# A change to a kernel

A Trainium2 kernel in raw Bass. Each change is traced through the code before it is run; then its result is given, and at the end why.

## The inputs

From the reference program:

~~~python
kernel_name = 'mk_xattn_ffn_d2_seqx_r8_8654d5'
~~~

The reference program's inputs, by name, type and shape:

~~~text
x: float32 [32, 64, 256]
ctx_2048: float32 [32, 64, 256]
L0_xattn_w: float32 [256]
L0_xattn_u: float32 [256]
L0_ffn_w1: float32 [704, 256]
L0_ffn_w2: float32 [256, 704]
L0_ffn_w3: float32 [704, 256]
L1_xattn_ln_w: float32 [256]
L1_xattn_ln_b: float32 [256]
L1_xattn_wq: float32 [2048, 256]
L1_xattn_wq_scale: float32 []
L1_xattn_q_in_scale: float32 [256]
L1_xattn_wqx: float32 [2048, 256]
L1_xattn_wqx_scale: float32 []
L1_xattn_qx_in_scale: float32 [256]
L1_xattn_wk: float32 [1024, 256]
L1_xattn_wk_scale: float32 []
L1_xattn_k_in_scale: float32 [256]
L1_xattn_wv: float32 [1024, 256]
L1_xattn_wv_scale: float32 []
L1_xattn_v_in_scale: float32 [256]
L1_xattn_w_kv_x: float32 [2048, 256]
L1_xattn_qln_w: float32 [128]
L1_xattn_qln_b: float32 [128]
L1_xattn_kln_w: float32 [128]
L1_xattn_kln_b: float32 [128]
L1_xattn_qxln_w: float32 [128]
L1_xattn_qxln_b: float32 [128]
L1_xattn_kxln_w: float32 [128]
L1_xattn_kxln_b: float32 [128]
L1_xattn_wproj: float32 [256, 4096]
L1_xattn_proj_w_scale: float32 []
L1_xattn_proj_in_scale: float32 []
L1_xattn_proj_smooth: float32 [4096]
L1_ffn_router_w: float32 [8, 256]
L1_ffn_w1: float32 [1024, 256]
L1_ffn_b1: float32 [1024]
L1_ffn_w2: float32 [256, 1024]
L1_ffn_b2: float32 [256]
~~~

## The kernel

This version passes the check below. Parts that the changes do not touch are left out, as marked.

~~~python
from contextlib import ExitStack
import concourse.bass as bass
from concourse import mybir
F32 = mybir.dt.float32
F32R = mybir.dt.float32r
BF16 = mybir.dt.bfloat16
F16 = mybir.dt.float16
U16 = mybir.dt.uint16
U32 = mybir.dt.uint32
ALU = mybir.AluOpType
ACT = mybir.ActivationFunctionType
AX = mybir.AxisListType
P = 128
B, S, C = 32, 64, 256
TOK = B * S
NT = TOK // P
KC = C // P
HID = 704
NH, G, D = 16, 8, 128
HPG = NH // G
E, CAP, FF = 8, 64, 1024
LN_EPS = 1e-5
QUANT_EPS = 1e-5
FP8_MAX = 448.0
ROUND32 = 1.5 * 2.0 ** 23
NEG_BIG = -1e38
LN_EXP_SET = "natural_log_exp_and_others"
PARAM_COLS = {}
# ... lines 29 to 33 left out
N_PARAM = sum(n for _, n in PARAM_COLS.values())
class Chain:
    def __init__(self, eng, sem):
        self.eng, self.sem, self.base, self.n = eng, sem, 0, 0
    def on(self, eng):
        self.eng = eng
        return self
    def at(self, base):
        self.base, self.n = base, 0
    def mark(self, ins):
        ins.then_inc(self.sem, 1)
        self.n += 1
    def settle(self):
        self.eng.wait_ge(self.sem, self.base + self.n)
# ... lines 48 to 50 left out
class StageSems:
    def __init__(self, nc, spent=None):
        self.nc, self.spent, self.made = nc, spent, []
# ... lines 54 to 68 left out
def build_program(nc, x, ctxT, params, w1T, w3T, w2T, wqT, wkT, wvT, wqxT, wkvxT, wprojT, routerT,
                  fw1T, fw2T, fb2, out):
    ctx = ExitStack()
    with ctx:
        def sb(name, shape, dt=F32, stack=ctx):
            return stack.enter_context(nc.sbuf_tensor(name, shape, dt))
        def sem(name):
            return ctx.enter_context(nc.semaphore(name))
        x_res = sb("x_res", [P, NT, C])
        par = sb("par", [P, N_PARAM])
        ident = sb("ident", [P, P])
        ones = sb("ones", [P, P])
        stat6 = sb("stat6", [P, NT, 6])
        mean = sb("mean", [P, NT])
        var, var0 = sb("var", [P, NT]), sb("var0", [P, NT])
        rstd = sb("rstd", [P, NT])
# ... lines 85 to 88 left out
        def col(name, i=0, n=1):
            at, _ = PARAM_COLS[name]
# ... lines 91 to 123 left out
    chain(nc.vector.tensor_scalar(k["mean"][:], c[:], 0.5, None, ALU.mult))
# ... lines 125 to 129 left out
    nc.scalar.activation(dst, tmp, ACT.Exp, scale=-0.5).then_inc(rs_ready, 1)
HC = -(-HID // P)
TAIL = HID - (HC - 1) * P
def ternary_weights(k, room, stack):
    n13, n2 = KC * HID, HC * C
    return dict(raw13=[room[:, n * n13:(n + 1) * n13].rearrange("p (h n) -> p h n", h=KC) for n in range(2)],
                raw2=room[:, 2 * n13:2 * n13 + n2].rearrange("p (a n) -> p a n", a=HC),
                asum=stack.enter_context(k["nc"].sbuf_tensor("asum", [P, 8], F32)),
                arrived=[k["sem"](f"tw_arrived{i}") for i in range(2)])
def load_ternary_weights(sp, tw, w1T, w3T, w2T):
    for raw, w in zip(tw["raw13"], (w1T, w3T)):
        sp.dma_start(raw, w.rearrange("(h p) n -> p h n", p=P)).then_inc(tw["arrived"][0], 16)
    full = (HC - 1) * P
    sp.dma_start(tw["raw2"][:, 0:HC - 1, :], w2T[0:full, :].rearrange("(a p) n -> p a n", p=P)
                 ).then_inc(tw["arrived"][1], 16)
    sp.dma_start(tw["raw2"][0:TAIL, HC - 1, :], w2T[full:HID, :]).then_inc(tw["arrived"][1], 16)
def sum_ternary_weights(act, nc, tw, unused, chain):
# ... lines 147 to 150 left out
    for i, part in enumerate(parts):
        if i in (0, 2 * KC):
            act.wait_ge(tw["arrived"][i // (2 * KC)], 32)
        rows, n = part.shape
# ... lines 155 to 168 left out
def wkv_stage(k, x, ctxT, params, ternary_w, aw, source):
    nc, sem, x_res, col, ident = k["nc"], k["stage_sem"], k["x_res"], k["col"], k["ident"]
    NG = 4
    BG = B // NG
    GT = NT // NG
    W = BG * S
    PAIRS = NT // 2
    with ExitStack() as own:
        def sb(name, shape, dt=F32):
            return own.enter_context(nc.sbuf_tensor(name, shape, dt))
        def psum(name, shape, dt=F32):
            return own.enter_context(nc.psum_tensor(name, shape, dt))
        z = sb("wkv_z", [P, NT, C])
        vT = sb("vT", [P, KC, B, S])
        nmr = sb("wkv_nmr", [P, NT])
        steps = sb("wkv_steps", [P, S])
        small = [sb(f"wkv_small{i}", [P, KC]) for i in range(5)]
# ... lines 186 to 201 left out
        nmr_ready, z_ready, z_dve, tab_ready = sem("wkv_nmr"), sem("wkv_z_ready"), sem("wkv_z_dve"), sem("wkv_tab")
# ... lines 203 to 205 left out
        nd_done, rcp_ready, y_ready, x_added = sem("wkv_nd"), sem("wkv_rcp"), sem("wkv_y_ready"), sem("wkv_x_added")
        with nc.Block() as block:
            @block.sync
            def _(sp):
                xr = x.rearrange("(j p) c -> p j c", p=P)
                for i in range(4):
                    sp.dma_start(x_res[:, 4 * i:4 * i + 4, :], xr[:, 4 * i:4 * i + 4, :]).then_inc(x_in[i], 16)
                    if i == 0:
                        sp.dma_start(k["par"][:], params).then_inc(par_in, 16)
# ... lines 215 to 220 left out
            def _(pool):
                nc.gpsimd.memset(ident[:], 0.0).then_inc(consts, 1)
# ... lines 223 to 227 left out
                nc.gpsimd.tensor_copy(identr[:], ident[:]).then_inc(consts, 1)
# ... lines 229 to 238 left out
            def _(dve):
# ... lines 240 to 262 left out
                nc.vector.tensor_tensor(tabp[1][:], tab[:], tabp[0][:].bitcast(F32), ALU.subtract).then_inc(tab_ready, 1)
# ... lines 264 to 266 left out
                nc.vector.scalar_tensor_tensor(nmr[:], k["mean"][:], -1.0, k["rstd"][:], ALU.mult, ALU.mult
                                               ).then_inc(nmr_ready, 1)
                for j in range(GT):
                    nc.vector.tensor_scalar(z[:, j, :], x_res[:, j, :], k["mean"][:, j:j + 1],
                                            k["rstd"][:, j:j + 1], ALU.subtract, ALU.mult).then_inc(z_dve, 1)
# ... lines 272 to 297 left out
                def tail(g):
# ... lines 299 to 310 left out
                    for m in pairs:
                        nc.vector.tensor_tensor(flat2(t_s[m % 2][:]), num_ps[m % 2][:], flat2(d[m % 2][:]), ALU.mult
                                                ).then_inc(y_ready, 1)
                    for m in pairs:
                        dve.wait_ge(y_ready, m + 1)
                        xt = x_res[:, 2 * m:2 * m + 2, :]
                        nc.vector.tensor_tensor(xt, xt, t_s[m % 2][:], ALU.subtract).then_inc(x_added, 1)
                    for m in pairs:
                        dve.wait_ge(x_added, m + 1)
# ... lines 320 to 328 left out
            def _(act):
# ... lines 330 to 333 left out
                def normalised(g):
                    act.wait_ge(nmr_ready, 1)
                    for j in range(GT * g, GT * (g + 1)):
                        nc.scalar.activation(z[:, j, :], x_res[:, j, :], ACT.Identity, scale=k["rstd"][:, j:j + 1],
                                             bias=nmr[:, j:j + 1]).then_inc(z_ready, 1)
# ... lines 339 to 351 left out
                def guess_rcp(g):
                    for m in range(GT // 2 * g, GT // 2 * (g + 1)):
                        act.wait_ge(nd_done, m + 1)
                        if m >= 2:
                            act.wait_ge(y_ready, m - 1)
                        dm = d[m % 2][:].rearrange("p j c -> p (j c)")
                        chain(nc.scalar.activation(dm, den_ps[m % 2][:], ACT.Ln))
                        nc.scalar.activation(dm, dm, ACT.Exp, scale=-1.0).then_inc(rcp_ready, 1)
# ... lines 360 to 375 left out
            def _(pe):
                def exponents(n):
                    g, h = divmod(n, KC)
                    for a, ps, freed in ((0, e_ps[n % 2], E_ready), (1, r_ps[n % 2], R_ready)):
# ... lines 380 to 385 left out
                        for j in range(GT):
                            last = nc.tensor.matmul(ps[:, j * P:(j + 1) * P], z[:, GT * g + j, h * P:(h + 1) * P],
                                                    ident[:], start=False, stop=(j == GT - 1), is_transpose=True)
                        last.then_inc((e_done, r_done)[a], 1)
                def sums(m):
                    g, at = divmod(m, GT // 2)
                    if m >= 2:
                        pe.wait_ge(y_ready, m - 1)
                    b = g % 2
                    for ps, state, now in ((den_ps[m % 2], q_s[b], R[b]), (num_ps[m % 2], p_s[b], Rv[b])):
                        for j in range(2):
                            for h in range(KC):
                                t0 = (2 * at + j) * P
                                for part in (state, now):
                                    last = nc.tensor.matmul(
                                        ps[:, (2 * j + h) * P:(2 * j + h + 1) * P],
                                        part[h][:].rearrange("p b s -> p (b s)")[:, t0:t0 + P], ident[:],
                                        start=(part is state), stop=(part is now), is_transpose=True)
                    last.then_inc(nd_done, 1)
                pe.wait_ge(consts, 4)
                pe.wait_ge(tab_ready, 1)
                pe.wait_ge(z_dve, GT)
                for g in range(NG):
                    if g:
                        pe.wait_ge(z_ready, GT * g)
                    exponents(2 * g)
                    exponents(2 * g + 1)
                    if g:
                        pe.wait_ge(pq_ready, 4 * g)
                        pe.wait_ge(Rv_ready, 2 * g)
                        for m in range(GT // 2 * (g - 1), GT // 2 * g):
                            sums(m)
                pe.wait_ge(pq_ready, 4 * NG)
# ... lines 419 to 449 stand in the diff
N_PHASES = 4
QC, KVC, PR = NH * D // 2, G * D // 2, NH // 2
N_HEADS = KC * (QC + KVC) // D
PIECE = C
def weight_set(k, stack, i):
    def pair(name, shape):
        return [stack.enter_context(k["nc"].sbuf_tensor(f"{name}{i}{p}", shape, F32R)) for p in range(2)]
    return dict(q=pair("wq", [P, KC, QC]), k=pair("wk", [P, KC, KVC]), v=pair("wv", [P, KC, KVC]),
                p=pair("wp", [P, PR, C]))
def attention_weights(k, stack, work):
    nc, sem = k["nc"], k["sem"]
    return dict(
        first_raw=work,
        sums=stack.enter_context(nc.sbuf_tensor("w_sums", [P, N_HEADS], F32)),
        scales=stack.enter_context(nc.sbuf_tensor("w_scales", [P, 4 * KC], F32)),
        arrived={part: sem(f"w_arrived_{part}") for part in "qkvp"}, scales_ready=sem("w_scales_ready"),
        sums_ready=sem("w_sums_ready"), scaled=sem("w_scaled"), centred=sem("w_centred"), upper=sem("w_upper"),
        lower=sem("w_lower"), head_scaled=sem("w_head_scaled"), head_sum=sem("w_head_sum"),
        head_centred=sem("w_head_centred"), piece_upper=sem("w_piece_upper"), piece_lower=sem("w_piece_lower"))
def phase_sources(wqT, wkT, wvT, wqxT, wkvxT, wprojT):
    def cols(w, at, n):
        return w[:, at:at + n].rearrange("(h p) n -> p h n", p=P)
    def rows(phase):
        return wprojT[phase * QC:(phase + 1) * QC, :].rearrange("(a p) n -> p a n", p=P)
    return [dict(q=cols(wqT, i * QC, QC), k=cols(wkT, i * KVC, KVC), v=cols(wvT, i * KVC, KVC), p=rows(i))
            for i in range(2)] + [
        dict(q=cols(wqxT, i * QC, QC), k=cols(wkvxT, i * KVC, KVC), v=cols(wkvxT, G * D + i * KVC, KVC), p=rows(2 + i))
        for i in range(2)]
def raw_views(work):
    kv = work[1][:].rearrange("p (c h n) -> p c h n", c=2, h=KC)
    return dict(q=work[2][:].rearrange("p (h n) -> p h n", h=KC), k=kv[:, 0], v=kv[:, 1],
                p=work[0][:].rearrange("p (a n) -> p a n", a=PR))
def load_weights(sp, aw, raw, source, parts):
    for part in parts:
        sp.dma_start(raw[part], source[part]).then_inc(aw["arrived"][part], 16)
def scale_col(aw, kind, h):
    return aw["scales"][:, kind * KC + h:kind * KC + h + 1]
def first_views(aw):
    return raw_views(aw["first_raw"])
def first_heads_act(act, nc, aw, first, last):
    raw = first_views(aw)
    for i in range(first, last):
        head = Head(aw, raw, 0, i)
        if head.first:
            act.wait_ge(aw["scales_ready"], 4)
            act.wait_ge(aw["arrived"][head.part], 16)
        nc.scalar.activation(head.w, head.w, ACT.Copy, scale=head.scale, accum_out=head.sum).then_inc(aw["scaled"], 1)
def first_scales_pool(nc, aw, col):
# ... lines 498 to 519 stand in the diff
             for at in range(0, n, LOWER_COLS)]
    def __init__(self, aw, c):
        self.part, at = self.PARTS[c]
        self.raw, self.upper, self.lower = (
            t.rearrange("p a n -> p (a n)")[:, at:at + LOWER_COLS]
            for t in (first_views(aw)[self.part], *(t[:] for t in aw["sets"][0][self.part])))
        first = (at + (KC * QC if self.part == "k" else 0)) // D
        self.sums = aw["sums"][:, first:first + LOWER_COLS // D] if self.part in "qk" else None
class Head:
    def __init__(self, aw, raw, phase, i):
        self.part, per = ("q", QC // D) if i < KC * QC // D else ("k", KVC // D)
        h, a = divmod(i if self.part == "q" else i - KC * QC // D, per)
        self.of = lambda t: t[:, h, a * D:(a + 1) * D]
        self.w = self.of(raw[self.part])
        self.sum = aw["sums"][:, i:i + 1]
        self.first = h == 0 and a == 0
        kind = {"q": 0, "k": 1}[self.part] if phase < 2 else {"q": 3, "k": None}[self.part]
        self.scale = 1.0 if kind is None else scale_col(aw, kind, h)
        self.count = N_HEADS * (phase - 1) + i + 1
N_PIECES = KC * (QC + 2 * KVC) // PIECE + PR
class Piece:
    def __init__(self, aw, raw, sets, phase, m):
        self.first = False
        for self.part, n in (("v", KC * KVC // PIECE), ("p", PR), ("q", KC * QC // PIECE), ("k", KC * KVC // PIECE)):
            if m < n:
                break
            m -= n
        self.first = m == 0
        if self.part == "p":
            at = (slice(None), m, slice(None))
        else:
            h, c = divmod(m, n // KC)
            at = (slice(None), h, slice(c * PIECE, (c + 1) * PIECE))
        self.raw = raw[self.part][at]
# ... lines 554 to 565 stand in the diff
        def psum(name, shape, dt=F32):
            return own.enter_context(nc.psum_tensor(name, shape, dt))
        raw13, raw2, asum = (k["tw"][n] for n in ("raw13", "raw2", "asum"))
        w13q = [sb(f"w{n}q", [P, KC, HID], BF16) for n in (1, 3)]
        w2q = sb("w2q", [P, HC, C], BF16)
        ws = sb("ws", [P, 4])
        iws = sb("iws", [P, 4])
        z = sb("tf_z", [P, NT, C])
        rounding = sb("tf_rounding", [P, 2])
# ... lines 575 to 614 stand in the diff
                dve_mean_var(k, chain, var_ready)
                dve.wait_ge(wsum_ready, 1)
                chain(nc.vector.tensor_reduce(ws[:, 0:3], y_ps[:, 0:6].rearrange("p (a b) -> p a b", b=2), AX.X,
                                              ALU.add))
                chain(nc.vector.tensor_tensor(ws[:, 2:3], y_ps[:, 6:7], ws[:, 2:3], ALU.add))
                chain(nc.vector.tensor_scalar(ws[:, 0:3], ws[:, 0:3], 1.0 / (HID * C), QUANT_EPS, ALU.mult, ALU.max))
                nc.vector.reciprocal(iws[:, 0:3], ws[:, 0:3]).then_inc(iws_ready, 1)
# ... lines 622 to 631 stand in the diff
                    nc.vector.tensor_scalar(dst, raw, -1.0, None, ALU.max).then_inc(w_ready, 1)
# ... lines 633 to 765 stand in the diff
                            m = min(P, HID - a * P)
# ... lines 767 to 773 stand in the diff
    chain(nc.vector.tensor_scalar(m, m, 2.0 ** -6, 1.5 * 2.0 ** 4, ALU.max, ALU.mult))
    chain(nc.vector.tensor_tensor(y, y, m, ALU.add))
    chain.mark(nc.vector.tensor_tensor(out, y, m, ALU.subtract))
def ln_quant_stage(k, xq8, aw, source):
    nc, sem, x_res, ident, col = k["nc"], k["stage_sem"], k["x_res"], k["ident"], k["col"]
    GT = 4
    NG = NT // GT
    W = GT * P
    with ExitStack() as own:
        def sb(name, shape, dt=F32):
            return own.enter_context(nc.sbuf_tensor(name, shape, dt))
        zs = sb("lq_z", [P, NT, C])
        def z(j):
            return zs[:, j, :]
        lnT = [sb(f"lnT{i}", [P, KC, W]) for i in range(2)]
        y = [sb(f"lq_y{i}", [P, 4 * KC, W], BF16) for i in range(2)]
# ... lines 790 to 796 left out
        z_ready, zT_ready, y_ready, xq_ready = sem("lq_z_ready"), sem("lq_zT_ready"), sem("lq_y_ready"), sem("lq_xq_ready")
# ... lines 798 to 801 left out
        with nc.Block() as block:
            @block.vector
            def _(dve):
                chain = k["dve_chain"].on(dve)
                nc.vector.reciprocal(inv[:], col("sq", 0, 4 * KC)).then_inc(inv_ready, 1)
# ... lines 807 to 819 left out
                chain(nc.vector.tensor_tensor(k["rstd"][:], k["rstd"][:], k["st"][1][:], ALU.mult))
                for j in range(NT):
                    nc.vector.tensor_scalar(z(j), x_res[:, j, :], k["mean"][:, j:j + 1],
                                            k["rstd"][:, j:j + 1], ALU.subtract, ALU.mult).then_inc(z_ready, 1)
                for g in range(NG):
                    dve.wait_ge(y_ready, 8 * g + 8)
                    fp8_rounding(chain, nc, y[g % 2][:], m[:], xq8[:, :, g * W:(g + 1) * W])
                    chain.settle()
                    nc.vector.memset(k["st"][1][:, 0:1], 0.0).then_inc(xq_ready, 1)
# ... lines 829 to 834 left out
            def _(pool):
                nc.gpsimd.tensor_scalar(minus_ident[:], ident[:], -1.0, None, ALU.mult).then_inc(ident_ready, 1)
            @block.tensor
            def _(pe):
# ... lines 839 to 848 left out
                for n in range(NG * KC):
                    g, h = divmod(n, KC)
                    pe.wait_ge(z_ready, GT * g + GT)
# ... lines 852 to 859 left out
            def _(act):
                chain = k["act_chain"].on(act)
                nc.scalar.preload_act_table_set(LN_EXP_SET)
                def lowers(first, last):
                    for c in range(first, last):
                        act.wait_ge(w_done, c + 1)
                        w = FirstLower(aw, c)
                        if w.sums is None:
                            nc.scalar.activation(w.lower, w_ps[c % 2][:], ACT.Copy).then_inc(w_taken, 1)
                            continue
                        for a in range(LOWER_COLS // D):
                            cols = slice(a * D, (a + 1) * D)
                            last_head = nc.scalar.activation(w.lower[:, cols], w_ps[c % 2][:, cols], ACT.Identity,
                                                             bias=w.sums[:, a:a + 1])
# ... lines 874 to 879 left out
                for g in range(NG):
                    for h in range(KC):
                        n = g * KC + h
                        act.wait_ge(zT_ready, n + 1)
                        nc.scalar.activation(lnT[g % 2][:, h, :], zT_ps[n % 4][:], ACT.Identity, scale=col("ln_w", h),
                                             bias=col("ln_b", h)).then_inc(lnT_ready, 1)
                    act.wait_ge(lnT_ready, KC * (g + 1))
                    if g >= 2:
                        act.wait_ge(xq_ready, g - 1)
                    for q in range(4):
                        for h in range(KC):
                            a = q * KC + h
                            nc.scalar.activation(y[g % 2][:, a, :], lnT[g % 2][:, h, :], ACT.Copy,
                                                 scale=inv[:, a:a + 1]).then_inc(y_ready, 1)
# ... lines 894 to 898 left out
class At:
    def __init__(self, n):
        self.n, self.live = n, 0 <= n < UNITS
        self.phase, self.o = divmod(n, PER_PHASE)
        self.cross = self.phase >= N_PHASES // 2
        self.half = n % 2
        self.turn = n // 2
        self.tile = self.turn % NT
        self.first_head = self.phase * PR + self.half * HU
    def count(self, per=1, more=None):
        return self.n * per + (per if more is None else more)
    def before(self, units, per=1):
        return None if self.n < units else (self.n - units + 1) * per
def attention_stage(k, xq8, aw, work, sources, ctxT):
    nc, sem, x_res, ident, col = k["nc"], k["sem"], k["x_res"], k["ident"], k["col"]
# ... lines 914 to 916 left out
    scale = 1.0 / root
    with ExitStack() as own:
        def sb(nm, shape, dt=F32):
            return own.enter_context(nc.sbuf_tensor(f"a_{nm}", shape, dt))
        def psum(nm, shape, dt=F32):
            return own.enter_context(nc.psum_tensor(f"a_{nm}", shape, dt))
# ... lines 923 to 925 left out
        sets = aw["sets"] + [weight_set(k, own, 1)]
# ... lines 927 to 957 left out
        sums_ready = sg("sums_ready")
# ... lines 959 to 964 left out
        y_ready, cat_ready, pj_done, x_added = sg("y_ready"), sg("cat_ready"), sg("pj_done"), sg("x_added")
# ... lines 966 to 980 left out
        with nc.Block() as block:
# ... lines 982 to 1000 left out
            def _(pool):
# ... lines 1002 to 1004 left out
                def convert(turn, third):
                    tile, par = turn % NT, turn % 2
# ... lines 1007 to 1016 left out
                    if 2 in third:
                        pool.wait_ge(ctx_in[par], 16 * (cross // 2 + 1))
                        nc.gpsimd.tensor_copy(ctx_p[par][0][:], ctx_t[par][:]).then_inc(ctx_upper, 1)
                        pool.wait_ge(ctx_upper, cross + 1)
                        nc.gpsimd.tensor_tensor(ctx_p[par][1][:], ctx_t[par][:], ctx_p[par][0][:].bitcast(F32),
                                                ALU.subtract).then_inc(ctx_ready, 1)
                convert(0, (0, 1, 2))
                for s in range(UNITS + 4):
                    u, norm, soft, out8 = At(s), At(s - 1), At(s - 3), At(s - 4)
                    if norm.live:
                        pool.wait_ge(sums_ready, norm.count())
                        wait_unit(pool, kn_ready, norm.before(1))
                        nc.gpsimd.tensor_tensor(r6[:], v6[:], minus_half[:], ALU.pow).then_inc(r_ready, 1)
                    if soft.live:
                        pool.wait_ge(rsum_ready, soft.count())
                        pool.wait_ge(exp_ready, soft.count(4))
                        wait_unit(pool, pt_done, soft.before(1))
# ... lines 1034 to 1043 left out
                    if out8.live:
                        pool.wait_ge(cadd_ready, out8.count())
                        wait_unit(pool, pj_done, out8.before(2))
                        nc.gpsimd.tensor_tensor(cat[out8.n % 2][:], tb[:], mb[:], ALU.subtract).then_inc(cat_ready, 1)
# ... lines 1048 to 1053 left out
            def _(dve):
# ... lines 1055 to 1065 left out
                def step(s):
# ... lines 1067 to 1131 left out
                    if pj.live and pj.n % 4 == 3:
                        dve.wait_ge(pj_done, pj.count())
                        xt = x_res[:, pj.tile - 1:pj.tile + 1, :]
# ... lines 1135 to 1157 left out
            def _(act):
                nc.scalar.preload_act_table_set(LN_EXP_SET)
                act.wait_ge(prep.sem, own_consts)
                def step(s):
                    u, sm, pv = (At(s - b) for b in (0, 2, 3))
                    if pv.live:
# ... lines 1164 to 1166 left out
                        for a in range(4):
                            nc.scalar.activation(pe_s[:, a * S:(a + 1) * S], sc_ps[:, a * S:(a + 1) * S], ACT.Exp,
                                                 bias=nmax[:, a:a + 1], accum_out=psum_s[:, a:a + 1]
# ... lines 1170 to 1180 left out
                    if sm.live:
                        act.wait_ge(t_done, sm.count())
                        nc.scalar.activation(kT[:], kT_ps, ACT.Identity, scale=kln_w[:, i:i + 1],
                                             bias=col(f"k{pre}ln_b")).then_inc(kT_ready, 1)
# ... lines 1185 to 1215 left out
            def _(pe):
# ... lines 1217 to 1224 left out
                def step(s):
# ... lines 1226 to 1234 left out
                    if pv.live:
                        pe.wait_ge(pT_ready, pv.count())
                        pe.wait_ge(qn_ready, min(pv.n + 3, UNITS))
                        for g in range(GU):
                            for b in range(2):
                                rows = slice(b * S, (b + 1) * S)
# ... lines 1241 to 1313 left out
def routed_ffn_stage(k, routerT, fw1T, fw2T, fb2, out):
    nc, sem, x_res, ident, col = k["nc"], k["sem"], k["x_res"], k["ident"], k["col"]
# ... lines 1316 to 1320 left out
    with ExitStack() as own:
        def sb(name, shape, dt=F32):
            return own.enter_context(nc.sbuf_tensor(name, shape, dt))
        def psum(name, shape, dt=F32):
            return own.enter_context(nc.psum_tensor(name, shape, dt))
        z = sb("rf_z", [P, NT, C])
        zT = [sb(f"rf_zT{i}", [P, 2 * KC * P]) for i in range(2)]
        raw = [sb(f"rf_raw{i}", [P, KC * FF]) for i in range(2)]
# ... lines 1329 to 1361 left out
        y_ps = [psum(f"rf_y_ps{i}", [P, 512]) for i in range(2)]
# ... lines 1363 to 1368 left out
        z_ready, zTt_ready, zT_ready = sem("rf_z_ready"), sem("rf_zTt_ready"), sem("rf_zT_ready")
# ... lines 1370 to 1378 left out
        y_ready, yo_ready = sem("rf_y_ready"), sem("rf_yo_ready")
# ... lines 1380 to 1442 left out
                    nc.vector.tensor_scalar(z[:, j, :], x_res[:, j, :], k["mean"][:, j:j + 1],
                                            k["rstd"][:, j:j + 1], ALU.subtract, ALU.mult).then_inc(z_ready, 1)
# ... lines 1445 to 1681 left out
~~~

## The check

Each version is built for the chip and then run in the instruction-level simulator with its race detector on. The run must end, and the outputs must be finite and agree with the reference within bounds. A version can fail by a data race, a semaphore race, a deadlock, NaN or inf, wrong values, a read of memory that it has not written, or a refusal by the build. The simulator fills memory that was never written with NaN and refuses most reads of bytes that still belong to an earlier tile. The race detector takes semaphore waits and drains, with what follows from them, as order. Queue order serves between TensorE's matmuls and transposes, except in the row-tile case below; on another engine it does not order a compute instruction's write after an earlier compute instruction's read, whatever the distance. It also counts as data races, when nothing orders them, two engines on one PSUM bank and 32-partition quadrant, reads included; two matmuls from different row tiles of one tiling mode into one bank and quadrant; and two Pool instructions in which different Q7 cores both read or both write the same 16 partitions, the cores being counted from each operand's start partition. A wait on an engine's compute instruction covers its earlier compute instructions. Most reads of SBUF or PSUM bytes last written under another tensor's name are refused, padding included.

## Change 1, to the kernel above

~~~diff
--- before.py
+++ after.py
@@ -419,31 +419,6 @@
                 pe.wait_ge(Rv_ready, 2 * NG)
                 for m in range(GT // 2 * (NG - 1), GT // 2 * NG):
                     sums(m)
-def pipeline(eng, step, rounds, width, lag, peel_last=False, peel=1):
-    for i in range(peel):
-        for o in range(width):
-            step(i, o)
-    with eng.Fori(peel, rounds - peel_last) as i:
-        for o in range(width):
-            step(i, o)
-    if peel_last:
-        for o in range(width):
-            step(rounds - 1, o)
-    for o in range(lag):
-        step(rounds, o)
-class Unit:
-    def __init__(self, i, o, width, rounds, back=0):
-        static = isinstance(i, int)
-        self.n = width * i + o - back
-        self.o = (o - back) % width
-        self.live = not static or 0 <= self.n < width * rounds
-        self.static = static
-    def count(self, per=1, more=0):
-        return self.n * per + more
-    def before(self, units, per=1):
-        if self.static and self.n < units:
-            return None
-        return (self.n - units + 1) * per
 def wait_unit(eng, sem, value):
     if value is not None:
         eng.wait_ge(sem, value)
@@ -498,22 +473,28 @@
     for n, (scales, wscale) in enumerate((("sq", "wq_s"), ("sk", "wk_s"), ("sv", "wv_s"), ("sqx", "wqx_s"))):
         nc.gpsimd.tensor_scalar(aw["scales"][:, n * KC:(n + 1) * KC], col(scales, 0, KC), col(wscale), None,
                                 ALU.mult).then_inc(aw["scales_ready"], 1)
-def first_uppers_act(act, nc, aw):
+def first_values_act(act, nc, aw):
+    v = raw_views(aw["first_raw"])["v"]
+    act.wait_ge(aw["arrived"]["v"], 16)
+    for h in range(KC):
+        nc.scalar.activation(v[:, h, :], v[:, h, :], ACT.Copy, scale=scale_col(aw, 2, h)).then_inc(aw["scaled"], 1)
+def first_uppers_act(act, nc, aw, s):
     raw = first_views(aw)
-    for h in range(KC):
-        if h == 0:
-            act.wait_ge(aw["arrived"]["v"], 16)
-        v = raw["v"][:, h, :]
-        nc.scalar.activation(v, v, ACT.Copy, scale=scale_col(aw, 2, h)).then_inc(aw["scaled"], 1)
-    act.wait_ge(aw["sums_ready"], 1)
-    for i in range(N_HEADS):
+    if s == 0:
+        act.wait_ge(aw["sums_ready"], 1)
+    for i in range(2 * s, min(2 * s + 2, N_HEADS)):
         head = Head(aw, raw, 0, i)
         nc.scalar.activation(head.of(aw["sets"][0][head.part][0][:]), head.w, ACT.Identity, bias=head.sum
                              ).then_inc(aw["upper"], 1)
-    act.wait_ge(aw["arrived"]["p"], 16)
-    act.wait_ge(aw["scaled"], N_HEADS + KC)
-    for part in "vp":
-        nc.scalar.activation(aw["sets"][0][part][0][:], raw[part], ACT.Copy).then_inc(aw["upper"], 1)
+    if s == 1:
+        act.wait_ge(aw["arrived"]["p"], 16)
+        act.wait_ge(aw["scaled"], N_HEADS + KC)
+    if 1 <= s <= 4:
+        rows = slice((s - 1) * PR // 4, s * PR // 4)
+        nc.scalar.activation(aw["sets"][0]["p"][0][:, rows, :], raw["p"][:, rows, :], ACT.Copy).then_inc(aw["upper"], 1)
+    if 5 <= s <= 6:
+        nc.scalar.activation(aw["sets"][0]["v"][0][:, s - 5, :], raw["v"][:, s - 5, :], ACT.Copy
+                             ).then_inc(aw["upper"], 1)
 LOWER_COLS = 512
 class FirstLower:
     PARTS = [(part, at) for part, n in (("q", KC * QC), ("k", KC * KVC), ("v", KC * KVC), ("p", PR * C))
@@ -554,12 +535,18 @@
         self.upper, self.lower = (t[at] for t in sets[phase % 2][self.part])
         self.scale = scale_col(aw, 2, h) if self.part == "v" and phase < 2 else None
 FIRST_HEAD_AT, FIRST_UPPER_AT, FIRST_LOWER_AT = 1, 5, 6
+class Tile:
+    def __init__(self, n, of=NT):
+        self.n, self.live = n, 0 <= n < of
+    def count(self, per=1, more=None):
+        return self.n * per + (per if more is None else more)
+    def before(self, tiles, per=1):
+        return None if self.n < tiles else (self.n - tiles + 1) * per
 def ternary_ffn_stage(k, aw):
     nc, sem, x_res, ident = k["nc"], k["stage_sem"], k["x_res"], k["ident"]
     BANK = 512
     HH = HID // 2
-    WIDTH = 4
-    ROUNDS = NT // WIDTH
+    Z_ACT = 7
     with ExitStack() as own:
         def sb(name, shape, dt=F32):
             return own.enter_context(nc.sbuf_tensor(name, shape, dt))
@@ -575,40 +562,45 @@
         amax = sb("tf_amax", [P, NT])
         qs = sb("tf_qs", [P, NT])
         tsc = sb("tf_tsc", [P, NT, 2])
-        cur = [sb(f"tf_cur{i}", [P, 2]) for i in range(4)]
-        xq = [sb(f"tf_xq{i}", [P, C], BF16) for i in range(2)]
+        nmr = sb("tf_nmr", [P, NT])
+        zr = [sb(f"tf_zr{i}", [P, C]) for i in range(2)]
         xqT = [sb(f"tf_xqT{i}", [P, C], BF16) for i in range(2)]
         gate = sb("tf_gate", [P, HID])
-        hm = sb("tf_hm", [P, HID])
-        hr = sb("tf_hr", [P, HID])
-        hq = [sb(f"tf_hq{i}", [P, HID], BF16) for i in range(2)]
+        hms = [sb(f"tf_hm{i}", [P, HID]) for i in range(2)]
+        hr = [sb(f"tf_hr{i}", [P, HID]) for i in range(2)]
         hqT = [sb(f"tf_hqT{i}", [P, HC * P], BF16) for i in range(2)]
-        small = sb("tf_small", [P, 4])
+        small = [sb(f"tf_small{i}", [P, 4]) for i in range(2)]
         gam = [sb(f"tf_gam{i}", [P, 1]) for i in range(4)]
-        identb = sb("identb", [P, P], BF16)
-        xT_ps = psum("tf_xT_ps", [P, 2 * BANK], BF16)
+        xT_ps = psum("tf_xT_ps", [P, BANK])
         h1_ps = [psum(f"h1_ps{i}", [P, BANK]) for i in range(2)]
         h3_ps = [psum(f"h3_ps{i}", [P, BANK]) for i in range(2)]
-        hT_ps = psum("hT_ps", [P, 2 * BANK], BF16)
+        hT_ps = psum("hT_ps", [P, 2 * BANK])
         y_ps = psum("tf_y_ps", [P, BANK])
-        idb_ready, wsum_ready, w_ready = sem("idb_ready"), sem("wsum_ready"), sem("tf_w_ready")
+        consts_ready, wsum_ready, w_ready = sem("tf_consts_ready"), sem("wsum_ready"), sem("tf_w_ready")
+        nmr_ready, z_ready, qs_ready = sem("tf_nmr_ready"), sem("tf_z_ready"), sem("tf_qs_ready")
         var_ready, rs_ready = k["ln_var_ready"], k["ln_rs_ready"]
         unit_done, iws_ready, rounded = sem("tf_unit_done"), sem("tf_iws_ready"), sem("tf_rounded")
-        xq_ready, xT_ready, xqT_ready = sem("tf_xq_ready"), sem("tf_xT_ready"), sem("tf_xqT_ready")
+        zr_ready, xT_ready, xqT_ready = sem("tf_zr_ready"), sem("tf_xT_ready"), sem("tf_xqT_ready")
+        top_ready, gam_ready = sem("tf_top_ready"), sem("tf_gam_ready")
         h_ready, gate_ready, hm_ready = sem("tf_h_ready"), sem("tf_gate_ready"), sem("tf_hm_ready")
-        hq_ready, hT_ready, hqT_ready = sem("tf_hq_ready"), sem("tf_hT_ready"), sem("tf_hqT_ready")
+        hr_ready, hT_ready, hqT_ready = sem("tf_hr_ready"), sem("tf_hT_ready"), sem("tf_hqT_ready")
         y_ready, x_added = sem("tf_y_ready"), sem("tf_x_added")
         with nc.Block() as block:
             @block.sync
             def _(sp):                sem.clear_spent(sp)
             @block.gpsimd
             def _(pool):
-                nc.gpsimd.tensor_copy(identb[:], ident[:]).then_inc(idb_ready, 1)
-                nc.gpsimd.memset(rounding[:, 0:1], ROUND32).then_inc(idb_ready, 1)
-                nc.gpsimd.memset(rounding[:, 1:2], -ROUND32).then_inc(idb_ready, 1)
+                nc.gpsimd.memset(rounding[:, 0:1], ROUND32).then_inc(consts_ready, 1)
+                nc.gpsimd.memset(rounding[:, 1:2], -ROUND32).then_inc(consts_ready, 1)
                 pool.wait_ge(aw["scaled"], N_HEADS)
                 nc.gpsimd.tensor_scalar(aw["sums"][:], aw["sums"][:], -1.0 / D, None, ALU.mult
                                         ).then_inc(aw["sums_ready"], 1)
+                for n in range(NT):
+                    pool.wait_ge(top_ready, n + 1)
+                    if n >= 4:
+                        pool.wait_ge(x_added, n - 3)
+                    nc.gpsimd.tensor_scalar(gam[n % 4][:], small[n % 2][:, 0:1], ws[:, 2:3], 1.0 / 127.0, ALU.mult,
+                                            ALU.mult).then_inc(gam_ready, 1)
             @block.vector
             def _(dve):
                 chain = k["dve_chain"].on(dve)
@@ -622,10 +614,11 @@
                 dve.wait_ge(rs_ready, LN_BEFORE["ternary"] + 1)
                 dve.wait_ge(var_ready, LN_BEFORE["ternary"] + 1)
                 rsqrt_newton(chain, nc, k["rstd"][:], k["rs0"][:], k["var"][:], k["st"][0][:])
-                for j in range(NT):
-                    chain.mark(nc.vector.tensor_scalar(z[:, j, :], x_res[:, j, :], k["mean"][:, j:j + 1],
-                                                       k["rstd"][:, j:j + 1], ALU.subtract, ALU.mult))
-                chain.settle()
+                nc.vector.scalar_tensor_tensor(nmr[:], k["mean"][:], -1.0, k["rstd"][:], ALU.mult, ALU.mult
+                                               ).then_inc(nmr_ready, 1)
+                for j in range(NT - Z_ACT):
+                    nc.vector.tensor_scalar(z[:, j, :], x_res[:, j, :], k["mean"][:, j:j + 1],
+                                            k["rstd"][:, j:j + 1], ALU.subtract, ALU.mult).then_inc(z_ready, 1)
                 def ternary(raw, n, dst):
                     chain(nc.vector.tensor_scalar(raw, raw, iws[0:raw.shape[0], n:n + 1], ROUND32, ALU.mult, ALU.add))
                     chain(nc.vector.tensor_scalar(raw, raw, -ROUND32, 1.0, ALU.add, ALU.min))
@@ -633,133 +626,138 @@
                 dve.wait_ge(iws_ready, 1)
                 ternary(raw2[:, 0:HC - 1, :], 2, w2q[:, 0:HC - 1, :])
                 ternary(raw2[0:TAIL, HC - 1, :], 2, w2q[0:TAIL, HC - 1, :])
+                dve.wait_ge(z_ready, NT)
                 chain(nc.vector.tensor_reduce(amax[:], z[:], AX.X, ALU.max, apply_absolute_value=True))
                 chain(nc.vector.tensor_scalar(amax[:], amax[:], QUANT_EPS, 1.0 / 127.0, ALU.max, ALU.mult))
                 chain.mark(nc.vector.tensor_scalar(tsc[:, :, 0], amax[:], ws[:, 0:1], None, ALU.mult))
                 chain.mark(nc.vector.tensor_scalar(tsc[:, :, 1], amax[:], ws[:, 1:2], None, ALU.mult))
-                chain(nc.vector.reciprocal(qs[:], amax[:]))
-                for j in range(NT):
-                    chain.mark(nc.vector.tensor_scalar(z[:, j, :], z[:, j, :], qs[:, j:j + 1], ROUND32,
-                                                       ALU.mult, ALU.add))
+                nc.vector.reciprocal(qs[:], amax[:]).then_inc(qs_ready, 1)
                 chain.settle()
                 steps = Chain(dve, unit_done)
-                def step(i, o):
-                    u, mid, late = (Unit(i, o, WIDTH, ROUNDS, b) for b in (0, 2, 4))
+                def step(s):
+                    mid, late = Tile(s - 2), Tile(s - 4)
                     if mid.live:
-                        steps.at(mid.count(6))
+                        par = mid.n % 2
+                        hm = hms[par]
+                        steps.at(mid.count(3, 0))
+                        wait_unit(dve, hr_ready, mid.before(2))
                         for c in range(2):
                             dve.wait_ge(gate_ready, mid.count(2, c + 1))
                             nc.vector.tensor_tensor(hm[:, c * HH:(c + 1) * HH], gate[:, c * HH:(c + 1) * HH],
                                                     h3_ps[c][:, 0:HH], ALU.mult).then_inc(hm_ready, 1)
                         dve.wait_ge(hm_ready, mid.count(2, 2))
-                        steps.mark(nc.vector.tensor_reduce(small[:, 0:1], hm[:], AX.X, ALU.max,
-                                                           apply_absolute_value=True))
-                    if u.live:
-                        wait_unit(dve, xT_ready, u.before(2))
-                        wait_unit(dve, gate_ready, u.before(4, 2))
-                        nc.vector.tensor_scalar(xq[u.o % 2][:], z[:, bass.ds(u.n, 1), :].rearrange("p a c -> p (a c)"),
-                                                -ROUND32, None, ALU.add).then_inc(xq_ready, 1)
-                        nc.vector.tensor_copy(cur[u.o][:], tsc[:, bass.ds(u.n, 1), :].rearrange("p a c -> p (a c)")
-                                              ).then_inc(xq_ready, 1)
-                    if mid.live:
-                        steps.settle()
-                        dve.wait_ge(xq_ready, mid.count(2, 2))
-                        steps(nc.vector.tensor_scalar(small[:, 0:1], small[:, 0:1], cur[mid.o][:, 1:2], QUANT_EPS,
-                                                      ALU.mult, ALU.max))
-                        steps.mark(nc.vector.reciprocal(small[:, 1:2], small[:, 0:1]))
-                        wait_unit(dve, x_added, mid.before(4))
-                        steps(nc.vector.tensor_scalar(gam[mid.o][:], small[:, 0:1], ws[:, 2:3], 1.0 / 127.0,
-                                                      ALU.mult, ALU.mult))
-                        steps.mark(nc.vector.tensor_scalar(small[:, 2:3], small[:, 1:2], cur[mid.o][:, 1:2], 127.0,
-                                                           ALU.mult, ALU.mult))
+                        wait_unit(dve, gam_ready, mid.before(2))
+                        steps(nc.vector.tensor_reduce(small[par][:, 3:4], hm[:], AX.X, ALU.max,
+                                                      apply_absolute_value=True))
+                        nc.vector.tensor_scalar(small[par][:, 0:1], small[par][:, 3:4], tsc[:, mid.n, 1:2], QUANT_EPS,
+                                                ALU.mult, ALU.max).then_inc(top_ready, 1)
+                        dve.wait_ge(top_ready, mid.count())
+                        steps(nc.vector.reciprocal(small[par][:, 1:2], small[par][:, 0:1]))
+                        steps.mark(nc.vector.tensor_scalar(small[par][:, 2:3], small[par][:, 1:2], tsc[:, mid.n, 1:2],
+                                                           127.0, ALU.mult, ALU.mult))
                     if late.live:
-                        dve.wait_ge(y_ready, late.count(1, 1))
-                        xt = x_res[:, bass.ds(late.n, 1), :].rearrange("p a c -> p (a c)")
-                        nc.vector.scalar_tensor_tensor(xt, y_ps[:, 0:C], gam[late.o][:], xt, ALU.mult, ALU.add
+                        dve.wait_ge(y_ready, late.count())
+                        dve.wait_ge(gam_ready, late.count())
+                        xt = x_res[:, late.n, :]
+                        nc.vector.scalar_tensor_tensor(xt, y_ps[:, 0:C], gam[late.n % 4][:], xt, ALU.mult, ALU.add
                                                        ).then_inc(x_added, 1)
                     if mid.live:
                         steps.settle()
-                        steps(nc.vector.tensor_scalar(hr[:], hm[:], small[:, 2:3], ROUND32, ALU.mult, ALU.add))
                         wait_unit(dve, hT_ready, mid.before(2))
-                        nc.vector.tensor_scalar(hq[mid.o % 2][:], hr[:], -ROUND32, None, ALU.add).then_inc(hq_ready, 1)
-                        dve.wait_ge(hq_ready, mid.count(1, 1))
-                pipeline(dve, step, ROUNDS, WIDTH, 4, peel=2)
+                        nc.vector.tensor_scalar(hr[par][:], hm[:], small[par][:, 2:3], ROUND32, ALU.mult, ALU.add
+                                                ).then_inc(hr_ready, 1)
+                for s in range(NT + 4):
+                    step(s)
             @block.scalar
             def _(act):
                 chain = k["act_chain"].on(act)
                 nc.scalar.preload_act_table_set(LN_EXP_SET)
                 act_rsqrt(act, nc, k["rs0"][:], k["var"][:], k["st"][2][:], var_ready, LN_BEFORE["ternary"] + 1,
                           chain, rs_ready)
+                act.wait_ge(nmr_ready, 1)
+                for j in range(NT - Z_ACT, NT):
+                    nc.scalar.activation(z[:, j, :], x_res[:, j, :], ACT.Identity, scale=k["rstd"][:, j:j + 1],
+                                         bias=nmr[:, j:j + 1]).then_inc(z_ready, 1)
                 act.wait_ge(iws_ready, 1)
-                act.wait_ge(idb_ready, 3)
+                act.wait_ge(consts_ready, 2)
                 for n in range(2):
                     nc.scalar.activation(raw13[n], raw13[n], ACT.Identity, scale=iws[:, n:n + 1],
                                          bias=rounding[:, 0:1]).then_inc(rounded, 1)
                 for n in range(2):
                     act.wait_ge(rounded, n + 1)
                     nc.scalar.activation(w13q[n][:], raw13[n], ACT.Sign, bias=rounding[:, 1:2]).then_inc(w_ready, 1)
-                first_uppers_act(act, nc, aw)
+                first_values_act(act, nc, aw)
                 nc.scalar.preload_act_table(ACT.Silu)
-                def step(i, o):
-                    u, mid, late = (Unit(i, o, WIDTH, ROUNDS, b) for b in (0, 1, 3))
+                act.wait_ge(z_ready, NT)
+                act.wait_ge(qs_ready, 1)
+                def quantised(u):
+                    wait_unit(act, xT_ready, u.before(2))
+                    nc.scalar.activation(zr[u.n % 2][:], z[:, u.n, :], ACT.Identity, scale=qs[:, u.n:u.n + 1],
+                                         bias=rounding[:, 0:1]).then_inc(zr_ready, 1)
+                def step(s):
+                    nxt, u, mid, late = (Tile(s - b) for b in (-1, 0, 1, 3))
                     if mid.live:
                         for c in range(2):
                             act.wait_ge(h_ready, mid.count(2, c + 1))
-                            act.wait_ge(xq_ready, mid.count(2, 2))
                             wait_unit(act, hm_ready, mid.before(1, 2))
                             nc.scalar.activation(gate[:, c * HH:(c + 1) * HH], h1_ps[c][:, 0:HH], ACT.Silu,
-                                                 scale=cur[mid.o][:, 0:1]).then_inc(gate_ready, 1)
+                                                 scale=tsc[:, mid.n, 0:1]).then_inc(gate_ready, 1)
                     if late.live:
-                        par = late.o % 2
-                        act.wait_ge(hT_ready, late.count(1, 1))
+                        par = late.n % 2
+                        act.wait_ge(hT_ready, late.count())
                         wait_unit(act, y_ready, late.before(2))
                         full = (HC - 1) * P
-                        nc.scalar.activation(hqT[par][:, 0:full], hT_ps[:, 0:full], ACT.Copy).then_inc(hqT_ready, 1)
-                        nc.scalar.activation(hqT[par][0:TAIL, full:full + P], hT_ps[0:TAIL, full:full + P], ACT.Copy
-                                             ).then_inc(hqT_ready, 1)
+                        nc.scalar.activation(hqT[par][:, 0:full], hT_ps[:, 0:full], ACT.Identity,
+                                             bias=rounding[:, 1:2]).then_inc(hqT_ready, 1)
+                        nc.scalar.activation(hqT[par][0:TAIL, full:full + P], hT_ps[0:TAIL, full:full + P],
+                                             ACT.Identity, bias=rounding[0:TAIL, 1:2]).then_inc(hqT_ready, 1)
                     if u.live:
-                        act.wait_ge(xT_ready, u.count(1, 1))
+                        act.wait_ge(xT_ready, u.count())
                         wait_unit(act, h_ready, u.before(2, 2))
-                        nc.scalar.activation(xqT[u.o % 2][:], xT_ps[:, 0:C], ACT.Copy).then_inc(xqT_ready, 1)
-                pipeline(act, step, ROUNDS, WIDTH, 3, peel=2)
+                        nc.scalar.activation(xqT[u.n % 2][:], xT_ps[:, 0:C], ACT.Identity, bias=rounding[:, 1:2]
+                                             ).then_inc(xqT_ready, 1)
+                    if nxt.live:
+                        quantised(nxt)
+                    if u.live:
+                        first_uppers_act(act, nc, aw, s)
+                quantised(Tile(0))
+                for s in range(NT + 3):
+                    step(s)
             @block.tensor
             def _(pe):
                 nc.tensor.matmul(y_ps[:, 0:8], k["ones"][:], asum[:], start=True, stop=True).then_inc(wsum_ready, 1)
-                pe.wait_ge(idb_ready, 1)
-                def step(i, o):
-                    u, mid, late = (Unit(i, o, WIDTH, ROUNDS, b) for b in (0, 1, 3))
+                def step(s):
+                    u, mid, late = (Tile(s - b) for b in (0, 1, 3))
                     if mid.live:
-                        if mid.static and mid.n == 0:
+                        if mid.n == 0:
                             pe.wait_ge(w_ready, 4)
-                        pe.wait_ge(xqT_ready, mid.count(1, 1))
+                        pe.wait_ge(xqT_ready, mid.count())
                         for c in range(2):
-                            if not (mid.static and mid.n == 0):
+                            if mid.n:
                                 pe.wait_ge(hm_ready, mid.count(2, c - 1))
                             for ps, w in ((h1_ps, w13q[0]), (h3_ps, w13q[1])):
                                 for h in range(KC):
-                                    last = nc.tensor.matmul(ps[c][:, 0:HH], xqT[mid.o % 2][:, h * P:(h + 1) * P],
+                                    last = nc.tensor.matmul(ps[c][:, 0:HH], xqT[mid.n % 2][:, h * P:(h + 1) * P],
                                                             w[:, h, c * HH:(c + 1) * HH], start=(h == 0),
                                                             stop=(h == KC - 1))
                             last.then_inc(h_ready, 1)
                     if late.live:
-                        par = late.o % 2
-                        pe.wait_ge(hq_ready, late.count(1, 1))
+                        par = late.n % 2
+                        pe.wait_ge(hr_ready, late.count())
                         wait_unit(pe, hqT_ready, late.before(1, 2))
                         for a in range(HC):
                             m = min(P, HID - a * P)
-                            last = nc.tensor.transpose(hT_ps[0:m, a * P:a * P + P], hq[par][:, a * P:a * P + m],
-                                                       identb[:])
+                            last = nc.tensor.transpose(hT_ps[0:m, a * P:a * P + P], hr[par][:, a * P:a * P + m],
+                                                       ident[:])
                         last.then_inc(hT_ready, 1)
                     if u.live:
-                        par = u.o % 2
-                        pe.wait_ge(xq_ready, u.count(2, 1))
+                        pe.wait_ge(zr_ready, u.count())
                         wait_unit(pe, xqT_ready, u.before(1))
                         for h in range(KC):
-                            last = nc.tensor.transpose(xT_ps[:, h * P:(h + 1) * P], xq[par][:, h * P:(h + 1) * P],
-                                                       identb[:])
+                            last = nc.tensor.transpose(xT_ps[:, h * P:(h + 1) * P], zr[u.n % 2][:, h * P:(h + 1) * P],
+                                                       ident[:])
                         last.then_inc(xT_ready, 1)
                     if late.live:
-                        par = late.o % 2
                         pe.wait_ge(hqT_ready, late.count(2, 2))
                         wait_unit(pe, x_added, late.before(1))
                         for a in range(HC):
@@ -767,7 +765,8 @@
                             last = nc.tensor.matmul(y_ps[:, 0:C], hqT[par][0:m, a * P:a * P + P], w2q[0:m, a, :],
                                                     start=(a == 0), stop=(a == HC - 1))
                         last.then_inc(y_ready, 1)
-                pipeline(pe, step, ROUNDS, WIDTH, 3)
+                for s in range(NT + 3):
+                    step(s)
 def fp8_rounding(chain, nc, y, m, out):
     chain(nc.vector.tensor_scalar(y, y, FP8_MAX, -FP8_MAX, ALU.min, ALU.max))
     chain(nc.vector.tensor_scalar(m.bitcast(U16), y.bitcast(U16), 0x7F80, None, ALU.bitwise_and))
~~~

### Trace

1. Hunks in order.
 - `pipeline` and `Unit` are removed.
 - `first_uppers_act` splits into `first_values_act` (raw v, `scaled`) and a per-step `first_uppers_act(..., s)` (`sets[0]`, `upper`).
 - Class `Tile` and `Z_ACT = 7` are added.
 - Buffers: `cur`, `xq`, `hq`, `identb` go. `nmr`, `zr` x2, `hms` x2, `hr` x2 and `small` x2 come. `xT_ps` and `hT_ps` become fp32. Semaphores are renamed or added.
 - Pool gets the `gam` loop.
 - DVE: `nmr`, nine z tiles, `qs_ready`, and a new static step.
 - ACT: seven z tiles, `quantised`, bias -ROUND32 on evacuation, and uppers in the loop.
 - PE: fp32 transposes from `zr` and `hr`, and a static loop.

2. PSUM space. `xT_ps` [P,512] fp32 is 1 bank, h1 2, h3 2, `hT_ps` 1024 fp32 is 2, y 1, which makes 8. The Trainium skill's PSUM page gives 8 banks of 2 KiB. The wkv stage's e, r, den and num tiles come two each, and e/r hold GT*P = 512 columns, so that stage also works with a full PSUM and leaves no sign of a persistent tile. The six transposes start at columns 0,128,...,640; none straddles column 512. The y matmul needs 256 columns of one bank.

3. SBUF. Old pieces: 32+1024+2816+2816+2816+16+256 = 9776 B. New: 64+2048+5632+5632+32 = 13408 B. Growth is about 3.6 KB per partition; the total cannot be formed from the printed lines.

4. Preamble. `nmr` reads `rstd` right after `rsqrt_newton`, where the old z loop also read it directly. ACT waits `nmr_ready` 1, which covers `rstd` and `mean` too. `z_ready` gets 9 from DVE and 7 from ACT. Could different increments meet a wait? Both waits ask for NT = 16, the whole total, so no. DVE reduces z only after 16. `tsc` is marked before the reciprocal that raises `qs_ready`; ACT waits `qs_ready`, so ACT's reads of `tsc` and `qs` are covered. DVE's own reads of `tsc` follow `chain.settle()`. Cycle? `iws_ready` is raised before DVE waits `rs_ready`, and ACT's z work precedes its `iws_ready` wait. No cycle.

5. `rounding`: two memsets, and ACT waits `consts_ready` 2. PE dropped its `idb_ready` wait; it now reads `ident`, written in the earlier stage, and `zr`, guarded by `zr_ready`.

6. zr/xT/xqT. `quantised(n)` waits `xT_ready` >= n-1, so transpose n-2 is over. PE tile n waits `zr_ready` n+1 and `xqT_ready` n, so ACT has left `xT_ps`. ACT writes `xqT[n%2]` after `h_ready` 2(n-1), which is both halves of tile n-2. For n=0 and 1 the waits vanish on untouched slots. At n=15, `quantised(16)` is not live.

7. h/gate/hm. PE tile n, half c waits `hm_ready` 2n+c-1: for n=1, c=0 that is 1, half 0 of tile 0, whose DVE product itself waited for the gate. So h1 and h3 of that half are free. ACT overwrites gate after `hm_ready` 2n. DVE writes `hms[n%2]` after `hr_ready` n-1, the last reader of tile n-2's values.

8. `small` and the chain. `steps.at(3n)`: reduce, reciprocal and final scale make 3 marks, matching the stride. The middle `tensor_scalar` is tracked by `top_ready` n+1. Column 3 feeds it after the reduce's settle. Column 0 is read by Pool; DVE waits `gam_ready` n-1 before reusing the pair, so Pool's read for n-2 is over. Column 2's reader, the `hr` write, is covered by `hr_ready`. Does column 2 arrive before `hr`? `steps.settle()` stands before it.

9. Pool `gam`. Operands are SBUF only, with a pointer scalar and an immediate, the form `first_scales_pool` nearly has. `ws` is older than `top_ready` on DVE. `gam[n%4]` waits `x_added` n-3, tile n-4. DVE reads after `gam_ready` n+1. All operands start at partition 0, so the Q7 cores own their usual partitions.

10. hr/hT/hqT/y. `hr[n%2]` is written after `hT_ready` n-1. `hT_ps` is rewritten after `hqT_ready` 2n, both ACT reads of tile n-1. `hqT[n%2]` waits `y_ready` n-1. `y_ps` waits `x_added` n. The weight-sum read of `y_ps` on DVE lies before `hr_ready`, which PE has met by its first y matmul. Rows 0:64 only are written and read in the tail columns, and `rounding[0:TAIL]` matches.

11. Deadlock, middle step s=8. PE does h of 7 (needs `xqT_ready` 8, ACT step 7; `hm_ready` 13, DVE tile 6 at step 8, whose gate is ACT step 7), then transposes 5 (`hr_ready` 6, DVE step 7), x-transposes 8 (`zr_ready` 9, ACT step 7), then y of 5 (hqT from ACT step 8; `x_added` 5, tile 4 at DVE step 8, whose `y_ready` 5 is PE step 7). ACT step 8 takes gate 7, hT 5, xT 8, all issued by PE before y of 5. DVE's `gam_ready` waits concern Pool tiles 4, whose `top_ready` was raised at step 6. No cycle. Last trips: PE and ACT run to s=18, tile 15; DVE to s=19, tile 15.

12. First uppers. N_HEADS = 2*1536/128 = 24; s=0..11 covers heads 0..23. p rows are 0:2, 2:4, 4:6, 6:8 at s=1..4; v planes 0,1 at s=5,6. s runs to 15, so all occur. At s=0 the wait on `sums_ready` covers heads' scaling through Pool's `scaled` 24. At s=1 `scaled` 26 covers v, scaled before the loop. `upper` totals 30 instead of 26: could a later wait be met too early? The printed ternary stage has no wait on it, and the FirstLower consumer sits in the next Block, after all increments. Any waiting line would be among those left out.

13. Values. z*qs+ROUND32 is rounded in fp32, transposed as fp32 into fp32 PSUM, then -ROUND32 gives integers up to 127, exact in bf16. ScalarE's affine is one FMA by the Trainium skill's ScalarE page, so only near-ties move, and likewise from `nmr` on seven tiles. Identity and Copy sit in every table set, so interleaving with Silu finds its entries.

14. Remaining names: `pipeline` and `Unit` have no printed user left; the attention stage prints `At`. No fault was found. The riskiest new access is Pool's read of `small[n%2][:, 0:1]` beside DVE's reuse; `wait_unit(dve, gam_ready, mid.before(2))` closes it. The forecast is a pass, with SBUF room and rounding ties as residual doubt.

Verdict before the run: it passes the check (chance of passing: 86 in 100).

### Result

The version passed the check. It also gave the right result on a Trainium2 chip.

## Why change 1 passed

A near version failed with a data race:

~~~text
RaceCondition: Single-core race (core 0)
WRITE(tf_hm) without proper synchronization with prior op READ(tf_hm) which is DVE instruction #182, but this WRITE is only synchronized with DVE instructions through #181.
Prior Instruction I-880 : DVE TensorScalarPtr wait:S[tf_unit_done]>=3 out=[dt.float32@tf_hr0_set:[[704, 128], [1, 704]]] in=[dt.float32@tf_hm_set:[[704, 128], [1, 704]], dt.float32@tf_small0_set+2:[[4, 128], [1, 1]], 12582912] op0=AluOpType.mult reverse0=False op1=AluOpType.add reverse1=False apply_transpose=False is_tensor_scalar_addr=False is_scalar_tensor_tensor=False is_tensor_tensor_scan=False negate_second_output=False  update:S[tf_hr_ready]++1
[cut]
~~~

From that version to this one:

~~~diff
--- before.py
+++ after.py
@@ -420,29 +420,4 @@
                 for m in range(GT // 2 * (NG - 1), GT // 2 * NG):
                     sums(m)
-def pipeline(eng, step, rounds, width, lag, peel_last=False, peel=1):
-    for i in range(peel):
-        for o in range(width):
-            step(i, o)
-    with eng.Fori(peel, rounds - peel_last) as i:
-        for o in range(width):
-            step(i, o)
-    if peel_last:
-        for o in range(width):
-            step(rounds - 1, o)
-    for o in range(lag):
-        step(rounds, o)
-class Unit:
-    def __init__(self, i, o, width, rounds, back=0):
-        static = isinstance(i, int)
-        self.n = width * i + o - back
-        self.o = (o - back) % width
-        self.live = not static or 0 <= self.n < width * rounds
-        self.static = static
-    def count(self, per=1, more=0):
-        return self.n * per + more
-    def before(self, units, per=1):
-        if self.static and self.n < units:
-            return None
-        return (self.n - units + 1) * per
 def wait_unit(eng, sem, value):
     if value is not None:
@@ -592,5 +567,5 @@
         xqT = [sb(f"tf_xqT{i}", [P, C], BF16) for i in range(2)]
         gate = sb("tf_gate", [P, HID])
-        hm = sb("tf_hm", [P, HID])
+        hms = [sb(f"tf_hm{i}", [P, HID]) for i in range(2)]
         hr = [sb(f"tf_hr{i}", [P, HID]) for i in range(2)]
         hqT = [sb(f"tf_hqT{i}", [P, HC * P], BF16) for i in range(2)]
@@ -664,5 +639,7 @@
                     if mid.live:
                         par = mid.n % 2
-                        steps.at(mid.count(4, 0))
+                        hm = hms[par]
+                        steps.at(mid.count(3, 0))
+                        wait_unit(dve, hr_ready, mid.before(2))
                         for c in range(2):
                             dve.wait_ge(gate_ready, mid.count(2, c + 1))
~~~

The place most easily broken is `hm`. Its last reader is the `tensor_scalar` into `hr[par]`, and DVE's next tile starts with products written into `hm`. DVE queue order does not protect that pair: the check states that on an engine other than TensorE it does not order a write after an earlier read.

Here `hm = hms[par]` sends the next tile to the other buffer. `wait_unit(dve, hr_ready, mid.before(2))` requires `hr_ready` >= n-1 before tile n writes, which covers the read of tile n-2. For tile 2 the value is 1, and tiles 0 and 1 meet fresh buffers.

The near version had one `tf_hm` and no such wait. Its message names I-880, the read of `tf_hm` into `tf_hr0`, and says that the later write was synchronized only through DVE instruction #181 while that read is #182. `tf_hr0` with `tf_unit_done` >= 3 is tile 0. The writer is likely tile 1's first product, since the cut message does not print it.

The near version also used `steps.at(mid.count(4, 0))` with three marks per tile. Tile 1's reduce would then wait for 4+1 = 5 with the count at 4, a hang by the code (not run, as the race came first). `mid.count(3, 0)` matches the marks.

The trace in hindsight. The forecast was right. Step 7 decided it: DVE writes `hms[n%2]`, so the next tile's write, which the near run reports against the read of the one `tf_hm`, goes to the other buffer. Step 8 recounted the three marks against the stride 3.

Step 14 names Pool's read of `small` as the riskiest access, while the near run failed at `hm`.

Step 2's reading of the earlier stage's PSUM, step 4's `rstd` through `rsqrt_newton`, and step 12's `upper` consumer rest on left-out lines. The pass settles the SBUF room left open in step 3, and for these inputs the rounding ties of step 13.

To carry over. When a loop on VectorE reuses a scratch buffer on each trip, find its last reader in the previous use and the semaphore wait that covers it before the next write. Recount the marks per trip against the stride given to the chain's base.
